# A change to a kernel

A Trainium2 kernel in raw Bass. Each change is traced through the code before it is run; then its result is given, and at the end why.

## The inputs

From the reference program:

~~~python
kernel_name = 'mk_recurrent_d1_jaxref_r8_0bddac'
_drawn_inputs = setup_inputs
def setup_inputs(seed: int=0):
    np.random.seed(seed)
    _w = jnp.asarray
    def _L0_attn_setup():
        import jax, jax.numpy as jnp
        import numpy as np
        DIM = 256
        HEADS = 32
        WINDOW = 8
        B = 4
        N = 197
        def _local_mask(w, n):
            i = jnp.arange(n)[:, None]
            j = jnp.arange(n)[None, :]
            d = jnp.abs(i - j).astype(jnp.float32)
            in_win = (j >= i - w) & (j < i + w)
            return jnp.where(in_win, (w - d / 2.0) / w, 0.0)
        key = jax.random.key(seed)
        k1, k2, k3, k4 = jax.random.split(key, 4)
        x = jax.random.normal(k1, (B, N, DIM), dtype=jnp.float32)
        qkv_w = jax.random.normal(k2, (3 * DIM, DIM), dtype=jnp.float32) * 0.02
        proj_w = jax.random.normal(k3, (DIM, DIM), dtype=jnp.float32) * 0.02
        proj_b = jax.random.normal(k4, (DIM,), dtype=jnp.float32) * 0.02
        return {'x': x, 'qkv_w': qkv_w, 'proj_w': proj_w, 'proj_b': proj_b}
    _L0_attn_in = _L0_attn_setup()
    def _L0_ffn_setup():
        import jax, jax.numpy as jnp
        import numpy as np
        SEQ, BS, D, F, E = (128, 2, 256, 256, 8)
        key = jax.random.key(seed)
        ks = jax.random.split(key, 8)
        s = 0.02
        return {'hidden_states': jax.random.normal(ks[0], (SEQ, BS, D), jnp.float32), 'router_w': jax.random.normal(ks[1], (D, E), jnp.float32) * s, 'gate_w': jax.random.normal(ks[2], (E, D, F), jnp.float32) * s, 'up_w': jax.random.normal(ks[3], (E, D, F), jnp.float32) * s, 'down_w': jax.random.normal(ks[4], (E, F, D), jnp.float32) * s, 'shared_gate_w': jax.random.normal(ks[5], (D, F), jnp.float32) * s, 'shared_up_w': jax.random.normal(ks[6], (D, F), jnp.float32) * s, 'shared_down_w': jax.random.normal(ks[7], (F, D), jnp.float32) * s}
    _L0_ffn_in = _L0_ffn_setup()
    _d = {'L0_attn_x': _L0_attn_in['x'], 'L0_attn_qkv_w': _L0_attn_in['qkv_w'], 'L0_attn_proj_w': _L0_attn_in['proj_w'], 'L0_attn_proj_b': _L0_attn_in['proj_b'], 'L0_ffn_router_w': _L0_ffn_in['router_w'], 'L0_ffn_gate_w': _L0_ffn_in['gate_w'], 'L0_ffn_up_w': _L0_ffn_in['up_w'], 'L0_ffn_down_w': _L0_ffn_in['down_w'], 'L0_ffn_shared_gate_w': _L0_ffn_in['shared_gate_w'], 'L0_ffn_shared_up_w': _L0_ffn_in['shared_up_w'], 'L0_ffn_shared_down_w': _L0_ffn_in['shared_down_w']}
    _x0 = _d['L0_attn_x']
    _d['L0_attn_x'] = jax.random.normal(jax.random.fold_in(jax.random.key(seed), 1), (8, 512, 256), dtype=_x0.dtype)
    del _x0
    return _d
def setup_inputs(seed=0):
    import zlib
    import numpy as np
    out = dict(_drawn_inputs(seed))
    spreads = {}
    factors = {'L0_attn_qkv_w': 8.0,
     'L0_attn_proj_w': 8.0,
     'L0_attn_proj_b': 8.0,
     'L0_ffn_router_w': 8.0,
     'L0_ffn_gate_w': 8.0,
     'L0_ffn_up_w': 8.0,
     'L0_ffn_down_w': 8.0,
     'L0_ffn_shared_gate_w': 8.0,
     'L0_ffn_shared_up_w': 8.0,
     'L0_ffn_shared_down_w': 8.0}
    for name, (base, spread) in spreads.items():
        noise = np.random.default_rng([zlib.crc32(name.encode()), seed]).standard_normal(out[name].shape)
        drawn = base * np.exp(spread * noise) if base else spread * noise
        out[name] = jnp.asarray(drawn.astype(out[name].dtype))
    for name, factor in factors.items():
        out[name] = (out[name] * factor).astype(out[name].dtype)
    return out
~~~

## The kernel

This version passes the check below. Parts that the changes do not touch are left out, as marked.

~~~python
from contextlib import ExitStack
import numpy as np
import concourse.bass as bass
from concourse import mybir
F32 = mybir.dt.float32
BF16 = mybir.dt.bfloat16
I32 = mybir.dt.int32
U32 = mybir.dt.uint32
ALU = mybir.AluOpType
ACT = mybir.ActivationFunctionType
AX = mybir.AxisListType.X
P = 128
BATCH, SEQ, C = 8, 512, 256
H, HD = 32, 8
WIN = 8
NTOK = BATCH * SEQ
T = NTOK // P
KC = C // P
E, F = 8, 256
NT = T + E - 1
NX = NT
EPS = 1e-5
NEG = -3e38
QB = 32
KW = QB + 2 * WIN - 1
KP = 64
HS = 4
G = H // HS
U = NTOK // (2 * QB)
UB = SEQ // (2 * QB)
HALF = 256
KH = HALF + 2 * WIN
NH = NTOK // HALF
UH = HALF // (2 * QB)
PADW = WIN + SEQ + 24
VC = HS * HD
VQ = C // HS
VW = VC + 1
VE = C + E
BW = G * KW
GROUPS = ((0, 4), (4, 12), (12, 20), (20, 28), (28, 32))
BT = SEQ // P
LN = ((0, BT), (BT, T))
SENDS = 4
ROUTE = BATCH
SENT = ROUTE + 2
SPS = 5
E0 = SENT + 8
NP = (NT + 1) // 2
EARLY = 4
MB = 4
CT = 2
NC = T // CT
LAST = U + 2
C_STEP = E0 + NP + 2
C_ID = 0
C_M = C_ID + P
C_BIAS = C_M + KW
C_HEAD = C_BIAS + C
C_STAY = C_HEAD + HS
C_TRI, C_ONE = C_STAY, C_STAY + P
C_FIRST = C_ONE + P
C_TILE = C_FIRST + E
C_MASK = C_TILE + NT
C_END = C_MASK + 6 * KW
def constants(bias):
# ... lines 67 to 78 left out
    key = np.arange(KW)[None, :]
    kinds = (band & (key >= WIN), band, band, band, band, band & (key < QB + WIN))
    c[:, C_MASK:] = np.concatenate([np.where(k, 0.0, NEG) for k in kinds], 1)
    return c
def block_of(n, i):
    return n // 2 * 4 + n % 2 + 2 * i
def mask_kind(n):
    return 0 if n % UB == 0 else 2 if n % UB == UB - 1 else 1
def first_key(n):
    return n // UB * PADW + block_of(n, 0) % (SEQ // QB) * QB
def pair_at(n, lag):
    p = n - E0 - lag
    return [i for i in (2 * p, 2 * p + 1) if 0 <= i < NX]
def jobs_of(n):
    if n == -1:
        return [("tp", 0), ("tp", 1), ("q", 0), ("k0", 0), ("k1", 0)]
    found = []
    h = n // UH + 1
    if h < NH and n % UH == 0:
        found += [("q", h), ("k0", h)]
    if h < NH and n % UH == 1:
        found.append(("k1", h))
    if 1 <= n < BATCH:
        found += [("tp", 2 * n), ("tp", 2 * n + 1)]
    if n == ROUTE:
        found.append(("cnt", 0))
    found += [("xc", i) for i in pair_at(n, 2)]
    found += [("xb", i) for i in pair_at(n, 1)]
    found += [("xa", i) for i in pair_at(n, 0)[:1]]
    if n < U and n % UB < 6:
        found.append((("sg", "su", "sg", "su", "sd", "sd")[n % UB], n))
    found += [("xa", i) for i in pair_at(n, 0)[1:]]
    if n < BATCH:
        found += [("v", t) for t in range(n * BT, n * BT + BT)]
    if n >= 4 and n % 2 == 0 and (n - 4) // 2 < T:
        found.append(("pr", (n - 4) // 2))
    return found
def silu_at(n):
    return [c for c in range(NC) if max(C_STEP + 1 + c, 2 * BT * (c // 2) + 5 + c % 2) == n]
def result_at(n):
    return [c for c in range(NC) if max(C_STEP + 2 + c, 4 * c + 6) == n]
ORDER = [job for n in range(-1, LAST + 1) for job in jobs_of(n)]
JOB = {job: k for k, job in enumerate(ORDER)}
def build(nc, x, wqkv_d, wproj_d, router_w, gate_w, up_w, down_w, sgate_w, sup_w, sdown_w,
          const, out, v_dram, xs_dram, ys_dram):
    ctx = ExitStack()
    with ctx:
        def sb(name, shape, dt=F32):
            return ctx.enter_context(nc.sbuf_tensor(name, shape, dt))
        def sem(name):
            return ctx.enter_context(nc.semaphore(name))
        X = sb("X", [P, T, C])
        xnT = sb("xnT", [P, BATCH, KC, PADW])
        SH0 = sb("SH0", [P, 4, C])
        qBD = [sb(f"qBD{i}", [P, KC, HALF // QB, HS, QB]) for i in range(2)]
        kBD = [sb(f"kBD{i}", [P, KC, HS, KH]) for i in range(2)]
        Sx = [sb(f"Sx{i}", [P, 2 * G, KP]) for i in range(3)]
        PTs = [sb(f"PTs{i}", [P, 2, KC, 2, P]) for i in range(2)]
        vS = [sb(f"vS{i}", [P, BT, VE]) for i in range(2)]
        VB = [sb(f"VB{i}", [P, 2, 2, HS, 2 * VW]) for i in range(2)]
        O = sb("O", [P, KC, 2, HS, HD])
        OT = [sb(f"OT{i}", [P, KC * 2, 2, QB]) for i in range(2)]
        mx = [sb(f"mx{i}", [P, 2 * G]) for i in range(3)]
        rs = [sb(f"rs{i}", [P, KC, 2, HS]) for i in range(2)]
        wqkv = sb("wqkv", [P, KC, 3 * C + E])
        wp = sb("wp", [P, KC, C])
        wsgu = sb("wsgu", [P, KC, 2 * F])
        wsdn = sb("wsdn", [P, KC, C])
        tg = sb("tg", [P, SEQ])
        ag = sb("ag", [P, SEQ])
        hTs = sb("hTs", [P, KC, SEQ])
        EB = sb("EB", [P, 2 * KC * 2 * F + 2 * KC * C])
        S0 = sb("S0", [P, EARLY, C])
        blank = sb("blank", [P, C])
        egu = EB[:, 0:2 * KC * 2 * F].rearrange("p (b k f) -> p b k f", b=2, k=KC)
        edn = EB[:, 2 * KC * 2 * F:].rearrange("p (b k c) -> p b k c", b=2, k=KC)
        stage = sb("stage", [P, 4, C])
        xT = sb("xT", [P, 2, KC, P])
        et = sb("et", [P, F])
        ea = sb("ea", [P, 2, F])
        ehT = sb("ehT", [P, 2, KC, P])
        yb = sb("yb", [P, 3, C])
        cst = sb("cst", [P, C_STAY])
        identb = sb("identb", [P, P], BF16)
        maskb = sb("maskb", [P, 6, HS, KW], BF16)
        slot = sb("slot", [P, T], U32)
        cnt = sb("cnt", [P, 5, E])
# ... lines 166 to 177 left out
        Y = [EB[:, i * CT * C:(i + 1) * CT * C] for i in range(3)]
        XR = [EB[:, (3 + i) * CT * C:(4 + i) * CT * C] for i in range(3)]
        ident = cst[:, C_ID:C_ID + P]
        mw = cst[:, C_M:C_M + KW]
        bias = cst[:, C_BIAS:C_BIAS + C]
        tri = rcst[:, C_TRI - C_STAY:C_TRI - C_STAY + P]
        ones = rcst[:, C_ONE - C_STAY:C_ONE - C_STAY + P]
        maskf = rcst[:, C_MASK - C_STAY:].rearrange("p (m k) -> p m k", m=6)
        psS = ctx.enter_context(nc.psum_tensor("psS", [P, 2, 512], F32))
        psV = ctx.enter_context(nc.psum_tensor("psV", [P, KC, 512], F32))
        psM = [ctx.enter_context(nc.psum_tensor(f"psM{i}", [P, 512], F32)) for i in range(MB)]
        def shared_rows(t):
            b, k = divmod(t, SEQ // P)
            rows = SH0 if b == 0 else xnT[:, b - 1].rearrange("p k c -> p (k c)")[:, 0:4 * C].rearrange("p (t c) -> p t c", c=C)
            return rows[:, k:k + CT, :]
        s_x = [sem(f"s_x{i}") for i in range(len(GROUPS))]
        s_const, s_wq, s_ws, s_wr, s_fill, s_zero, s_cast, s_one, s_pad = (
            sem("s_" + n) for n in ("const", "wq", "ws", "wr", "fill", "zero", "cast", "one", "pad"))
        s_dve, s_bn, s_var, s_sqrt = (sem("s_" + n) for n in ("dve", "bn", "var", "sqrt"))
        n_xn, n_xT, n_lgc = (sem("n_" + n) for n in ("xn", "xT", "lgc"))
        r_sc, r_tanh, r_sce, r_oh, r_cnt, r_slot, r_row, r_tab = (
            sem("r_" + n) for n in ("sc", "tanh", "sce", "oh", "cnt", "slot", "row", "tab"))
        r_scat = [sem(f"r_scat{i}") for i in range(SENDS)]
        m_full = [sem(f"m_full{i}") for i in range(MB)]
        a_qk, a_S, a_mul, a_max, a_sub, a_exp, a_PT, a_V, a_PV, a_rec, a_nrm, a_OT, a_s = (
            sem("a_" + n) for n in ("qk", "S", "mul", "max", "sub", "exp", "PT", "V", "PV", "rec", "nrm", "OT", "s"))
        x_v, x_vd = ([sem(f"x_{n}{i}") for i in range(2)] for n in ("v", "vd"))
        f_tg, f_ag, f_hT, f_sh = (sem("f_" + n) for n in ("tg", "ag", "hT", "sh"))
        b_in, b_wd, b_st = ([sem(f"b_{n}{i}") for i in range(k)] for n, k in (("in", 4), ("wd", 2), ("st", 3)))
        b_wg = [sem(f"b_wg{i}") for i in range(2)]
        b_xT, b_et, b_ea, b_hT, b_y = (sem("b_" + n) for n in ("xT", "et", "ea", "hT", "y"))
        d_y, d_x, d_st = ([sem(f"d_{n}{i}") for i in range(3)] for n in ("y", "x", "st"))
        d_z, d_t, d_w, d_g, d_o = (sem("d_" + n) for n in ("z", "t", "w", "g", "o"))
        x_tiles = x.rearrange("(t p) c -> p t c", p=P)
        out_v = out.rearrange("(t p) c -> p t c", p=P)
        def attended(t):
            return S0[:, t:t + 1, :] if t < EARLY else X[:, t:t + 1, :]
        def full(eng, job):
            eng.wait_ge(m_full[JOB[job] % MB], JOB[job] // MB + 1)
            return psM[JOB[job] % MB]
        def freed(eng, job):
            kind, i = job
            if kind in ("q", "k0", "k1"):
                eng.wait_ge(a_qk, 3 * i + ("q", "k0", "k1").index(kind) + 1)
            elif kind == "cnt":
                eng.wait_ge(r_cnt, 1)
            elif kind == "tp":
# ... lines 225 to 227 left out
            elif kind == "v":
                eng.wait_ge(a_V, i + 1)
            elif kind == "xb":
                eng.wait_ge(b_hT, i + 1)
# ... lines 232 to 239 left out
            else:
                eng.wait_ge(a_s, i + 1)
        block = ctx.enter_context(nc.Block())
        @block.sync
        def _(sp):
# ... lines 245 to 256 left out
            for lo, hi in ((0, WIN), (WIN + SEQ, PADW)):
                sp.dma_start(v_rows[lo:hi], blank[0:hi - lo, :].unsqueeze(1).broadcast_to([hi - lo, BATCH, C])).then_inc(s_pad, 16)
            sp.wait_ge(s_zero, 2)
            sp.wait_ge(s_one, 1)
            def fill(i):
                n_r = min(4, NT - 4 * i)
                sp.dma_start(xs_dram[i * 4 * P:(i * 4 + n_r) * P, :].rearrange("(p r) c -> p r c", r=n_r),
                             blank[:, :].unsqueeze(1).broadcast_to([P, n_r, C])).then_inc(s_fill, 16)
            def keep_v(b):
                sp.wait_ge(a_V, BT * (b + 1))
                at = b * PADW + WIN
                sp.dma_start(v_dram[at:at + SEQ, :].rearrange("(t p) c -> p t c", p=P), vS[b % 2][:, :, 0:C]).then_inc(x_vd[b % 2], 16)
            def spread_v(n):
                b = n // UB
                sp.wait_ge(x_vd[b % 2], 16 * (b // 2 + 1))
                if n == 0:
                    sp.wait_ge(s_pad, 16 * 2)
                if n >= 2:
                    sp.wait_ge(a_PV, n - 1)
                at = first_key(n)
                for h in range(HS):
                    sp.dma_start(VB[n % 2][QB * h:QB * h + QB, :, :, h, 1:1 + VQ].rearrange("p i k c -> p (i k) c"),
                                 v_dram[at:at + P, h * VQ:(h + 1) * VQ].rearrange("(a p) c -> p a c", p=QB)).then_inc(x_v[n % 2], 16)
            def expert(i):
                return sp.value_load(etabi[0:1, i:i + 1], min_val=0, max_val=E - 1)
            def load_weights(i):
                e = expert(i)
                if i >= 2:
                    full(sp, ("xb", i - 2))
                for w, c0 in ((gate_w, 0), (up_w, F)):
                    sp.dma_start(egu[:, i % 2, :, c0:c0 + F],
                                 w[bass.ds(e, 1)].rearrange("e (k p) f -> p (e k) f", p=P)).then_inc(b_wg[i % 2], 16)
            def load_down(i):
                e = expert(i)
                if i >= 2:
                    full(sp, ("xc", i - 2))
                sp.dma_start(edn[:, i % 2, :, :],
                             down_w[bass.ds(e, 1)].rearrange("e (k p) c -> p (e k) c", p=P)).then_inc(b_wd[i % 2], 16)
            def load_rows(i):
                if i >= 4:
                    full(sp, ("xa", i - 4))
                sp.dma_start(stage[:, i % 4, :], xs_dram[i * P:(i + 1) * P, :]).then_inc(b_in[i % 4], 16)
            def load_x(c):
                b = c % 3
                if c == 0:
                    full(sp, ("xc", NX - 1))
                if c >= 3:
                    sp.wait_ge(d_st[b], 16 * (c // 3))
                sp.dma_start(XR[b].rearrange("p (t c) -> p t c", t=CT), x_tiles[:, c * CT:(c + 1) * CT, :]).then_inc(d_x[b], 16)
            def store(c):
                b = c % 3
                sp.wait_ge(d_o, c + 1)
                sp.dma_start(out_v[:, c * CT:(c + 1) * CT, :], XR[b].rearrange("p (t c) -> p t c", t=CT)).then_inc(d_st[b], 16)
# ... lines 310 to 343 left out
        def _(pool):
# ... lines 345 to 356 left out
            nc.gpsimd.tensor_copy(identb[:, :], ident).then_inc(s_cast, 1)
            nc.gpsimd.tensor_copy(maskb[:, :, :, :], maskf.unsqueeze(2).broadcast_to([P, 6, HS, KW])).then_inc(s_cast, 1)
            def scatter(t):
                pool.wait_ge(r_row, t + 1)
                pool.indirect_dma_start(xs_dram, bass.IndirectOffsetOnAxis(ap=slot[:, t:t + 1], axis=0),
                                        X[:, t, :], None).then_inc(r_scat[t // (T // SENDS)], 16)
            def subtract(n):
                pool.wait_ge(a_max, n + 1)
                s = Sx[n % 3][:, :, 0:KW]
                nc.gpsimd.tensor_tensor(s, s, mx[n % 3][:, :].unsqueeze(2).broadcast_to([P, 2 * G, KW]),
                                        ALU.subtract).then_inc(a_sub, 1)
            def gather(c):
                b = c % 3
                if c == 0:
                    for k in range(3):
                        pool.wait_ge(b_st[k], 16 * len(range(k, NX, 3)))
                if c >= 3:
                    pool.wait_ge(d_w, c - 2)
                for k in range(CT):
                    t = c * CT + k
                    pool.indirect_dma_start(Y[b][:, k * C:(k + 1) * C], None, ys_dram,
                                            bass.IndirectOffsetOnAxis(ap=slot[:, t:t + 1], axis=0)).then_inc(d_y[b], 16)
            def combine(c):
                b = c % 3
                z = shared_rows(c * CT).rearrange("p t c -> p (t c)")
                pool.wait_ge(d_y[b], 16 * CT * (c // 3 + 1))
                pool.wait_ge(f_sh, c + 1)
                nc.gpsimd.tensor_tensor(z, Y[b], z, ALU.add).then_inc(d_z, 1)
# ... lines 385 to 402 left out
        def _(act):
            def copy(dst, src):
                return nc.scalar.activation(dst, src, ACT.Copy)
            def rows_of(k):
                ps = full(act, ("tp", k))
                if k == 0:
                    act.wait_ge(s_zero, 1)
                b, t = divmod(2 * k, BT)
                at = WIN + t * P
                copy(xnT[:, b, :, at:at + 2 * P], ps[:, :].rearrange("p (k c) -> p k c", k=KC)).then_inc(n_xT, 1)
            def qk_out(kind, h):
                ps = full(act, (kind, h))
                if h == 0:
                    act.wait_ge(s_zero, 2)
                if h >= 2:
                    act.wait_ge(a_S, UH * (h - 1))
                if kind == "q":
                    q = ps[:, :].rearrange("p (k b q) -> p k b q", k=KC, q=QB)
                    for i in range(HS):
                        last = nc.scalar.activation(qBD[h % 2][:, :, :, i, :], q, ACT.Copy, scale=cst[:, C_HEAD + i:C_HEAD + i + 1])
                else:
                    j = int(kind[1])
                    for i in range(HS):
                        rows = slice(32 * i, 32 * i + 32)
                        last = copy(kBD[h % 2][rows, j, i, :], ps[rows, 0:KH])
                last.then_inc(a_qk, 1)
            def exps(n):
                act.wait_ge(a_sub, n + 1)
                s = Sx[n % 3][:, :, 0:KW]
                nc.scalar.activation(s, s, ACT.Exp).then_inc(a_exp, 1)
            def v_out(t):
                ps, b = full(act, ("v", t)), t // BT
                if b >= 2:
                    act.wait_ge(x_vd[b % 2], 16 * (b // 2))
                    act.wait_ge(n_lgc, b - 1)
                copy(vS[b % 2][:, t % BT, :], ps[:, 0:VE]).then_inc(a_V, 1)
            def shared(kind, n):
                k, b = n % UB, n // UB
                ps = full(act, (kind, n))
                if kind == "sg":
                    g = 2 * b + k // 2
                    if g >= 1:
                        act.wait_ge(f_ag, g)
                    nc.scalar.activation(tg[:, :], ps[:, :], ACT.Tanh, scale=0.5).then_inc(f_tg, 1)
                if kind == "sd":
                    copy(shared_rows(b * 4 + (k - 4) * 2), ps[:, :].rearrange("p (t c) -> p t c", c=C)).then_inc(f_sh, 1)
            def x_out(i):
                ps = full(act, ("xa", i))
                if i >= 2:
                    full(act, ("xb", i - 2))
                copy(xT[:, i % 2, :, :], ps[:, 0:C].rearrange("p (k c) -> p k c", k=KC)).then_inc(b_xT, 1)
            def gate_out(i):
                ps = full(act, ("xb", i))
                if i >= 1:
                    act.wait_ge(b_ea, i)
                nc.scalar.activation(et[:, :], ps[:, 0:F], ACT.Tanh, scale=0.5).then_inc(b_et, 1)
            def y_out(i):
                ps = full(act, ("xc", i))
                if i >= 3:
                    act.wait_ge(b_st[i % 3], 16 * (i // 3))
                copy(yb[:, i % 3, :], ps[:, 0:C]).then_inc(b_y, 1)
                act.wait_ge(b_y, i + 1)
                act.dma_start(ys_dram[i * P:(i + 1) * P, :], yb[:, i % 3, :]).then_inc(b_st[i % 3], 16)
            def silu(c):
                act.wait_ge(d_z, c + 1)
                z = shared_rows(c * CT).rearrange("p t c -> p (t c)")
                nc.scalar.activation(Y[c % 3], z, ACT.Tanh, scale=0.5).then_inc(d_t, 1)
            def deviation(i):
                lo, hi = LN[i]
                act.wait_ge(s_var, i + 1)
                nc.scalar.activation(mv[:, 2, lo:hi], mv[:, 1, lo:hi], ACT.Sqrt).then_inc(s_sqrt, 1)
            deviation(0)
# ... lines 475 to 479 left out
            def score():
                act.wait_ge(r_sc, 1)
                nc.scalar.activation(mv[:, 5, :], mv[:, 4, :], ACT.Tanh, scale=0.5).then_inc(r_tanh, 1)
            def scale(t):
                if t == 0:
                    act.wait_ge(r_sce, 1)
                nc.scalar.activation(X[:, t, :], X[:, t, :], ACT.Copy, scale=mv[:, 7, t:t + 1]).then_inc(r_row, 1)
            for n in range(LAST + 1):
                if 1 <= n <= U:
                    exps(n - 1)
                for c in silu_at(n):
                    silu(c)
                for job in jobs_of(n):
                    if job[0] in ("q", "k0", "k1"):
                        qk_out(*job)
                    if job[0] == "tp":
                        rows_of(job[1])
                if n == ROUTE:
                    score()
                for t in range((n - SENT) * SPS, min((n - SENT + 1) * SPS, T)):
                    if t >= 0:
                        scale(t)
                for i in pair_at(n, 2)[:1]:
                    y_out(i)
                for i in pair_at(n, 2)[1:]:
                    y_out(i)
                for i in pair_at(n, 1):
                    gate_out(i)
                for i in pair_at(n, 0)[:1]:
                    x_out(i)
                for job in jobs_of(n):
                    if job[0] in ("sg", "sd"):
                        shared(*job)
                for i in pair_at(n, 0)[1:]:
                    x_out(i)
                for job in jobs_of(n):
                    if job[0] == "v":
                        v_out(job[1])
        @block.vector
        def _(dve):
            tt, ts, stt = nc.vector.tensor_tensor, nc.vector.tensor_scalar, nc.vector.scalar_tensor_tensor
            copy, reduce = nc.vector.tensor_copy, nc.vector.tensor_reduce
            done = [0]
            def step(ins):
                ins.then_inc(s_dve, 1)
                done[0] += 1
                dve.wait_ge(s_dve, done[0])
            def moments(i):
                dve.wait_ge(s_x[i], 16)
                for t in range(*GROUPS[i]):
                    nc.vector.bn_stats(stats[:, t:t + 1, :], X[:, t:t + 1, :]).then_inc(s_bn, 1)
            def variance(i):
                lo = slice(*LN[i])
                dve.wait_ge(s_bn, LN[i][1])
                me, m2e, mo, m2o = (stats[:, lo, k] for k in (1, 2, 4, 5))
                m = lambda k: mv[:, k, lo]
                tt(m(0), me, mo, ALU.add)
                tt(m(3), me, mo, ALU.subtract)
                step(tt(m(4), m2e, m2o, ALU.add))
                ts(m(0), m(0), 0.5, None, ALU.mult)
                step(tt(m(3), m(3), m(3), ALU.mult))
                step(ts(m(4), m(4), 1.0 / C, EPS, ALU.mult, ALU.add))
                step(ts(m(3), m(3), 0.25, None, ALU.mult))
                step(tt(m(1), m(3), m(4), ALU.add))
                copy(m(7), m(1)).then_inc(s_var, 1)
            def deviation(i):
                m = lambda k: mv[:, k, slice(*LN[i])]
                dve.wait_ge(s_sqrt, i + 1)
                step(nc.vector.reciprocal(m(3), m(2)))
                step(tt(m(3), m(3), m(1), ALU.mult))
                step(tt(m(3), m(3), m(2), ALU.add))
                step(ts(m(3), m(3), 0.5, None, ALU.mult))
                step(nc.vector.reciprocal(m(6), m(3)))
            def normalise(b):
                for t in range(b * BT, b * BT + BT):
                    ins = ts(X[:, t, :], X[:, t, :], mv[:, 0, t:t + 1], mv[:, 6, t:t + 1], ALU.subtract, ALU.mult)
                    if t % 2:
                        ins.then_inc(n_xn, 1)
            def logits(b):
                dve.wait_ge(a_V, BT * (b + 1))
                copy(lg[:, b * BT:(b + 1) * BT, :], vS[b % 2][:, :, C:VE]).then_inc(n_lgc, 1)
            v3 = lambda k: rt[:, k, :].rearrange("p (t e) -> p t e", e=E)
            def choose():
                dve.wait_ge(n_lgc, BATCH)
                step(reduce(mv[:, 4, :], lg[:, :, :], AX, ALU.max))
                copy(mv[:, 7, :], mv[:, 4, :]).then_inc(r_sc, 1)
                step(tt(v3(0), lg[:, :, :], mv[:, 4, :].unsqueeze(2).broadcast_to([P, T, E]), ALU.is_ge))
                first = rcst[:, C_FIRST - C_STAY:C_FIRST - C_STAY + E].unsqueeze(1).broadcast_to([P, T, E])
                step(tt(v3(0), v3(0), first, ALU.mult))
                step(reduce(mv[:, 3, :], v3(0), AX, ALU.max))
                tt(v3(1), first, mv[:, 3, :].unsqueeze(2).broadcast_to([P, T, E]), ALU.is_equal).then_inc(r_oh, 1)
            def score():
                dve.wait_ge(r_tanh, 1)
                ts(mv[:, 7, :], mv[:, 5, :], 0.5, 0.5, ALU.mult, ALU.add).then_inc(r_sce, 1)
            def rank():
                ps = full(dve, ("cnt", 0))
                copy(rt[:, 0, :], ps[:, 0:T * E])
                copy(rt[:, 2, :], ps[:, T * E:2 * T * E]).then_inc(r_cnt, 1)
                dve.wait_ge(r_cnt, 1)
                for e in range(E):
                    ins = nc.vector.tensor_tensor_scan(v3(3)[:, :, e], ones[:, 0:T], v3(2)[:, :, e], 0.0, ALU.mult, ALU.add)
                step(ins)
            def tiles_of():
                step(copy(cnt[:, 0, :], v3(3)[:, T - 1, :]))
                step(ts(cnt[:, 1, :], cnt[:, 0, :], float(P - 1), None, ALU.add))
                step(copy(cnti[:, :], cnt[:, 1, :]))
                step(ts(cnti[:, :], cnti[:, :], 7, None, ALU.arith_shift_right))
                step(copy(cnt[:, 2, :], cnti[:, :]))
                step(nc.vector.tensor_tensor_scan(cnt[:, 3, :], ones[:, 0:E], cnt[:, 2, :], 0.0, ALU.mult, ALU.add))
                step(tt(cnt[:, 4, :], cnt[:, 3, :], cnt[:, 2, :], ALU.subtract))
                step(ts(cnt[:, 4, :], cnt[:, 4, :], float(P), None, ALU.mult))
            def slots():
                step(tt(rt[:, 3, :], rt[:, 3, :], rt[:, 2, :], ALU.subtract))
                step(tt(rt[:, 3, :], rt[:, 3, :], rt[:, 0, :], ALU.add))
                step(tt(v3(3), v3(3), cnt[:, 4, :].unsqueeze(1).broadcast_to([P, T, E]), ALU.add))
                step(tt(rt[:, 3, :], rt[:, 3, :], rt[:, 1, :], ALU.mult))
                step(reduce(mv[:, 3, :], v3(3), AX, ALU.add))
                copy(slot[:, :], mv[:, 3, :]).then_inc(r_slot, 1)
            def table():
                step(tt(etab[:, :, :], rcst[:, C_TILE - C_STAY:C_TILE - C_STAY + NT].unsqueeze(2).broadcast_to([P, NT, E]),
                        cnt[:, 3, :].unsqueeze(1).broadcast_to([P, NT, E]), ALU.is_ge))
                step(reduce(etabs[:, :], etab[:, :, :], AX, ALU.add))
                step(ts(etabs[:, :], etabs[:, :], float(E - 1), None, ALU.min))
                copy(etabi[:, :], etabs[:, :]).then_inc(r_tab, 1)
            def weigh(n):
                dve.wait_ge(a_S, n + 1)
                if n == 0:
                    dve.wait_ge(s_zero, 2)
                if n >= 3:
                    dve.wait_ge(a_PT, n - 2)
                s = Sx[n % 3][:, :, :].rearrange("p (j g) k -> p j g k", j=KC)[:, :, :, 0:KW]
                tt(s, psS[:, :, 0:BW].rearrange("p j (g k) -> p j g k", k=KW),
                   mw.unsqueeze(1).unsqueeze(1).broadcast_to([P, 2, G, KW]), ALU.mult).then_inc(a_mul, 1)
            def largest(n):
                dve.wait_ge(a_mul, n + 1)
                if n >= 3:
                    dve.wait_ge(a_sub, n - 2)
                reduce(mx[n % 3][:, :], Sx[n % 3][:, :, 0:KW], AX, ALU.max).then_inc(a_max, 1)
            def gate(i):
                ps = full(dve, ("xb", i))
                dve.wait_ge(b_et, i + 1)
                if i >= 2:
                    dve.wait_ge(b_hT, i - 1)
                stt(ea[:, i % 2, :], et[:, :], 1.0, ps[:, 0:F], ALU.add, ALU.mult).then_inc(b_ea, 1)
            def gated(i):
                ps = full(dve, ("xb", i))
                if i >= 2:
                    full(dve, ("xc", i - 2))
                dve.wait_ge(b_ea, i + 1)
                stt(ehT[:, i % 2, :, :].rearrange("p k t -> p (k t)"), ea[:, i % 2, :], 0.5, ps[:, F:2 * F],
                    ALU.mult, ALU.mult).then_inc(b_hT, 1)
            def flipped(n):
                dve.wait_ge(a_exp, n + 1)
                if n >= 2:
                    dve.wait_ge(a_PV, n - 1)
                for k in range(2):
                    last = nc.vector.transpose(PTs[n % 2][:, k, :, :, :].rearrange("p j i (r q) -> p (j i r) q", q=QB),
                                               Sx[n % 3][:, :, k * QB:(k + 1) * QB])
                last.then_inc(a_PT, 1)
            def divide(n):
                dve.wait_ge(a_PV, n + 1)
                for j in range(KC):
                    sums = psV[:, j, j:j + 2 * HS * VW].rearrange("p (i c) -> p i c", c=VW)[:, :, VC * j]
                    ins = nc.vector.reciprocal(rs[n % 2][:, j, :, :].rearrange("p i s -> p (i s)"), sums)
                ins.then_inc(a_rec, 1)
                dve.wait_ge(a_rec, n + 1)
                if n >= 1:
                    dve.wait_ge(a_OT, n)
                v = psV[:, :, 1:1 + 2 * HS * VW].rearrange("p j (i c) -> p j i c", c=VW)
                inverse = rs[n % 2][:, :, :, :].rearrange("p j i s -> p j (i s)")
                o = O[:, :, :, :, :].rearrange("p j i s d -> p j (i s) d")
                for h in range(HS):
                    rows = slice(QB * h, QB * h + QB)
                    last = tt(o[rows], v[rows, :, :, HD * h:HD * h + HD],
                              inverse[rows].unsqueeze(3).broadcast_to([QB, KC, 8, HD]), ALU.mult)
                last.then_inc(a_nrm, 1)
            def turned(n):
                t = n // 2
                if t >= 2 and n % 2 == 0:
                    full(dve, ("pr", t - 2))
                dve.wait_ge(a_nrm, n + 1)
                nc.vector.transpose(OT[t % 2][:, :, n % 2, :], O[:, :, :, :, :].rearrange("p j i s d -> p (j i) (s d)")).then_inc(a_OT, 1)
            def shared(kind, n):
                b, c = n // UB, n % UB // 2
                ps = full(dve, (kind, n))
                if kind == "sg":
                    dve.wait_ge(f_tg, 2 * b + c + 1)
                    stt(ag[:, :], tg[:, :], 1.0, ps[:, :], ALU.add, ALU.mult).then_inc(f_ag, 1)
                else:
                    dve.wait_ge(f_ag, 2 * b + c + 1)
                    if b >= 1 and c == 0:
                        full(dve, ("sd", (b - 1) * UB + 5))
                    stt(hTs[:, c, :], ag[:, :], 0.5, ps[:, :], ALU.mult, ALU.mult).then_inc(f_hT, 1)
            def attention(t):
                ps = full(dve, ("pr", t))
                if t >= EARLY:
                    dve.wait_ge(r_scat[t // (T // SENDS)], 16 * (T // SENDS))
                tt(attended(t), ps[:, 0:C].unsqueeze(1), bias.unsqueeze(1), ALU.add).then_inc(a_s, 1)
            def silu(c):
                b = c % 3
                z = shared_rows(c * CT).rearrange("p t c -> p (t c)")
                dve.wait_ge(d_t, c + 1)
                stt(z, Y[b], 1.0, z, ALU.add, ALU.mult).then_inc(d_w, 1)
            def result(c):
                b, t = c % 3, CT * c
                s = (S0[:, t:t + CT, :] if t < EARLY else X[:, t:t + CT, :]).rearrange("p t c -> p (t c)")
                dve.wait_ge(a_s, CT * c + CT)
                dve.wait_ge(d_w, c + 1)
                stt(s, shared_rows(t).rearrange("p t c -> p (t c)"), 0.5, s, ALU.mult, ALU.mult).then_inc(d_g, 1)
                dve.wait_ge(d_x[b], 16 * (c // 3 + 1))
                dve.wait_ge(d_g, c + 1)
                tt(XR[b], s, XR[b], ALU.add).then_inc(d_o, 1)
            moments(0)
            variance(0)
# ... lines 694 to 698 left out
            for v in VB:
                for h in range(HS):
                    for c in (0, 2 * VW - 1):
                        ins = nc.vector.memset(v[QB * h:QB * h + QB, :, :, h, c:c + 1], 1.0)
            ins.then_inc(s_one, 1)
            for n in range(LAST + 1):
                if n < U:
                    weigh(n)
                    largest(n)
                if n == 0:
                    variance(1)
                    deviation(1)
                if n + 1 < BATCH:
                    normalise(n + 1)
                if n == ROUTE:
                    rank()
                    tiles_of()
                if n == ROUTE + 1:
                    score()
                    slots()
                if n == ROUTE + 2:
                    table()
                if 0 <= n - 1 < U:
                    flipped(n - 1)
                for i in pair_at(n, 1)[:1]:
                    gate(i)
                    gated(i)
                if 0 <= n - 2 < U:
                    divide(n - 2)
                    turned(n - 2)
                for i in pair_at(n, 1)[1:]:
                    gate(i)
                    gated(i)
                for job in jobs_of(n):
                    if job[0] in ("sg", "su"):
                        shared(*job)
                for c in silu_at(n):
                    silu(c)
                if n < BATCH:
                    logits(n)
                for job in jobs_of(n):
                    if job[0] == "pr":
                        attention(job[1])
                if n == ROUTE - 1:
                    choose()
                for c in result_at(n):
                    result(c)
        @block.tensor
        def _(pe):
            mm, flip = nc.tensor.matmul, nc.tensor.transpose
            def bank(job):
                if JOB[job] >= MB:
                    freed(pe, ORDER[JOB[job] - MB])
                return psM[JOB[job] % MB]
            def posted(last, job):
                last.then_inc(m_full[JOB[job] % MB], 1)
            def rows(k):
                ps = bank(("tp", k))
                pe.wait_ge(n_xn, k + 1)
                for kc in range(KC):
                    for i in range(2):
                        last = flip(ps[:, (2 * kc + i) * P:(2 * kc + i + 1) * P], X[:, 2 * k + i, kc * P:(kc + 1) * P], ident)
                posted(last, ("tp", k))
            def project(kind, h):
                ps = bank((kind, h))
                b, at = h // 2, h % 2 * HALF
                pe.wait_ge(n_xT, 2 * b + 2)
                if kind == "q":
                    for j in range(KC):
# ... lines 768 to 776 left out
            def scores(n):
                h, u = divmod(n, UH)
                if n == 0:
                    pe.wait_ge(s_cast, 2)
                if n >= 1:
                    pe.wait_ge(a_mul, n)
                if u == 0:
                    pe.wait_ge(a_qk, 3 * h + 3)
                kind = 2 * mask_kind(n)
                for j in range(KC):
                    mm(psS[:, j, 0:BW], identb[:, :], maskb[:, kind:kind + 2, :, :].rearrange("p i r k -> p (i r k)"),
                       start=True, stop=False)
                    for i in range(2):
                        k = block_of(n, i) % (HALF // QB)
                        last = mm(psS[:, j, i * HS * KW:(i + 1) * HS * KW], qBD[h % 2][:, j, k, :, :].rearrange("p s q -> p (s q)"),
                                  kBD[h % 2][:, j, :, k * QB:k * QB + KW], start=False, stop=i == 1)
                last.then_inc(a_S, 1)
            def values(t):
                ps, b = bank(("v", t)), t // BT
                at = WIN + t % BT * P
                pe.wait_ge(n_xT, 2 * b + 2)
                if t == 0:
                    pe.wait_ge(s_wr, 16)
                for kc in range(KC):
                    last = mm(ps[:, 0:VE], xnT[:, b, kc, at:at + P], wqkv[:, kc, 2 * C:3 * C + E], start=kc == 0, stop=kc == KC - 1)
                posted(last, ("v", t))
            def weighted(n):
                pe.wait_ge(a_PT, n + 1)
                pe.wait_ge(x_v[n % 2], 16 * HS * (n // 2 + 1))
                if n == 0:
                    pe.wait_ge(s_one, 1)
                if n >= 1:
                    pe.wait_ge(a_nrm, n)
                for j in range(KC):
                    for i in range(2):
                        at = j + i * HS * VW
                        for k in range(2):
                            last = mm(psV[:, j, at:at + HS * VW], PTs[n % 2][:, k, j, i, :],
                                      VB[n % 2][:, i, k, :, VW * j:VW * j + VW], start=k == 0, stop=k == 1)
                last.then_inc(a_PV, 1)
            def output(t):
                ps = bank(("pr", t))
                pe.wait_ge(a_OT, 2 * t + 2)
                for j in range(KC):
                    last = mm(ps[:, 0:C], OT[t % 2][:, 2 * j:2 * j + 2, :, :].rearrange("p i a q -> p (i a q)"), wp[:, j, :],
                              start=j == 0, stop=j == KC - 1)
                posted(last, ("pr", t))
            def shared(kind, n):
                b, k = divmod(n, UB)
                ps = bank((kind, n))
                if n == 0:
                    pe.wait_ge(s_ws, 16 * 4)
                if kind == "sd":
                    pe.wait_ge(f_hT, 2 * b + 2)
                    for i in range(2):
                        at = ((k - 4) * 2 + i) * P
                        for fc in range(KC):
                            last = mm(ps[:, i * C:(i + 1) * C], hTs[:, fc, at:at + P], wsdn[:, fc, :],
                                      start=fc == 0, stop=fc == KC - 1)
                else:
                    at = k // 2 * P + (F if kind == "su" else 0)
                    for kc in range(KC):
                        last = mm(ps[:, :], wsgu[:, kc, at:at + P], xnT[:, b, kc, WIN:WIN + SEQ],
                                  start=kc == 0, stop=kc == KC - 1)
                posted(last, (kind, n))
            def counts():
                ps = bank(("cnt", 0))
                pe.wait_ge(r_oh, 1)
                mm(ps[:, 0:T * E], tri, rt[:, 1, :], start=True, stop=True)
                posted(mm(ps[:, T * E:2 * T * E], ones, rt[:, 1, :], start=True, stop=True), ("cnt", 0))
            def expert_rows(i):
                ps = bank(("xa", i))
                pe.wait_ge(b_in[i % 4], 16 * (i // 4 + 1))
                for kc in range(KC):
                    last = flip(ps[:, kc * P:(kc + 1) * P], stage[:, i % 4, kc * P:(kc + 1) * P], ident)
                posted(last, ("xa", i))
            def expert_up(i):
                ps = bank(("xb", i))
                pe.wait_ge(b_xT, i + 1)
                pe.wait_ge(b_wg[i % 2], 32 * (i // 2 + 1))
                for f in range(2 * F // P):
                    for kc in range(KC):
                        last = mm(ps[:, f * P:(f + 1) * P], egu[:, i % 2, kc, f * P:(f + 1) * P], xT[:, i % 2, kc, :],
                                  start=kc == 0, stop=kc == KC - 1)
                posted(last, ("xb", i))
            def expert_down(i):
                ps = bank(("xc", i))
                pe.wait_ge(b_hT, i + 1)
                pe.wait_ge(b_wd[i % 2], 16 * (i // 2 + 1))
                for fc in range(KC):
                    last = mm(ps[:, 0:C], ehT[:, i % 2, fc, :], edn[:, i % 2, fc, :], start=fc == 0, stop=fc == KC - 1)
                posted(last, ("xc", i))
            pe.wait_ge(s_const, 16 * 2)
            rows(0)
            rows(1)
            pe.wait_ge(s_wq, 16)
            for kind in ("q", "k0", "k1"):
                project(kind, 0)
# ... lines 875 to 906 left out
_INS = ["L0_attn_x", "L0_attn_qkv_w", "L0_attn_proj_w", "L0_ffn_router_w", "L0_ffn_gate_w",
        "L0_ffn_up_w", "L0_ffn_down_w", "L0_ffn_shared_gate_w", "L0_ffn_shared_up_w", "L0_ffn_shared_down_w"]
def laid_out(name, a):
    if name == "L0_attn_x":
        return a.reshape(BATCH * SEQ, C)
    if name == "L0_attn_qkv_w":
        w = a.T
        values = w[:, 2 * C:].reshape(C, KC, HS, HS, HD).transpose(0, 3, 1, 2, 4).reshape(C, C)
        return np.concatenate([w[:, 0:2 * C], values], 1)
    if name == "L0_attn_proj_w":
        return a.T.reshape(KC, P, C).transpose(1, 0, 2)
    return a
def kernel(**inputs):
# ... lines 920 to 924 left out
    for name in _INS:
        a = _np.ascontiguousarray(laid_out(name, _np.asarray(inputs[name])))
        arrays["in_" + name] = a
        args.append(nc.dram_tensor("in_" + name, a.shape, F32, kind="ExternalInput").ap())
    arrays["const"] = constants(_np.asarray(inputs["L0_attn_proj_b"]))
    args.append(nc.dram_tensor("const", (P, C_END), F32, kind="ExternalInput").ap())
    args.append(nc.dram_tensor("out_0", (BATCH * SEQ, C), F32, kind="ExternalOutput").ap())
    for name, shape in (("v_dram", (BATCH * PADW, C)), ("xs_dram", (NT * P, C)), ("ys_dram", (NT * P, C))):
        args.append(nc.dram_tensor(name, shape, F32, kind="Internal").ap())
# ... lines 934 to 937 left out
~~~

## The check

Each version is built for the chip and then run in the instruction-level simulator with its race detector on. The run must end, and the outputs must be finite and agree with the reference within bounds. A version can fail by a data race, a semaphore race, a deadlock, NaN or inf, wrong values, a read of memory that it has not written, or a refusal by the build. The simulator fills memory that was never written with NaN and refuses most reads of bytes that still belong to an earlier tile.

## Change 1, to the kernel above

~~~diff
--- before.py
+++ after.py
@@ -136,6 +136,7 @@
         PTs = [sb(f"PTs{i}", [P, 2, KC, 2, P]) for i in range(2)]
         vS = [sb(f"vS{i}", [P, BT, VE]) for i in range(2)]
         VB = [sb(f"VB{i}", [P, 2, 2, HS, 2 * VW]) for i in range(2)]
+        Or = sb("Or", [P, KC, 2, HS, HD])
         O = sb("O", [P, KC, 2, HS, HD])
         OT = [sb(f"OT{i}", [P, KC * 2, 2, QB]) for i in range(2)]
         mx = [sb(f"mx{i}", [P, 2 * G]) for i in range(3)]
@@ -199,8 +200,8 @@
             sem("r_" + n) for n in ("sc", "tanh", "sce", "oh", "cnt", "slot", "row", "tab"))
         r_scat = [sem(f"r_scat{i}") for i in range(SENDS)]
         m_full = [sem(f"m_full{i}") for i in range(MB)]
-        a_qk, a_S, a_mul, a_max, a_sub, a_exp, a_PT, a_V, a_PV, a_rec, a_nrm, a_OT, a_s = (
-            sem("a_" + n) for n in ("qk", "S", "mul", "max", "sub", "exp", "PT", "V", "PV", "rec", "nrm", "OT", "s"))
+        a_qk, a_S, a_mul, a_max, a_sub, a_exp, a_PT, a_V, a_PV, a_O, a_rec, a_nrm, a_OT, a_s = (
+            sem("a_" + n) for n in ("qk", "S", "mul", "max", "sub", "exp", "PT", "V", "PV", "O", "rec", "nrm", "OT", "s"))
         x_v, x_vd = ([sem(f"x_{n}{i}") for i in range(2)] for n in ("v", "vd"))
         f_tg, f_ag, f_hT, f_sh = (sem("f_" + n) for n in ("tg", "ag", "hT", "sh"))
         b_in, b_wd, b_st = ([sem(f"b_{n}{i}") for i in range(k)] for n, k in (("in", 4), ("wd", 2), ("st", 3)))
@@ -430,6 +431,16 @@
                 act.wait_ge(a_sub, n + 1)
                 s = Sx[n % 3][:, :, 0:KW]
                 nc.scalar.activation(s, s, ACT.Exp).then_inc(a_exp, 1)
+            def o_out(n):
+                act.wait_ge(a_PV, n + 1)
+                if n >= 1:
+                    act.wait_ge(a_nrm, n)
+                v = psV[:, :, 1:1 + 2 * HS * VW].rearrange("p j (i c) -> p j i c", c=VW)
+                o = Or[:, :, :, :, :].rearrange("p j i s d -> p j (i s) d")
+                for h in range(HS):
+                    rows = slice(QB * h, QB * h + QB)
+                    last = copy(o[rows], v[rows, :, :, HD * h:HD * h + HD])
+                last.then_inc(a_O, 1)
             def v_out(t):
                 ps, b = full(act, ("v", t)), t // BT
                 if b >= 2:
@@ -503,7 +514,11 @@
                     y_out(i)
                 for i in pair_at(n, 2)[1:]:
                     y_out(i)
-                for i in pair_at(n, 1):
+                for i in pair_at(n, 1)[:1]:
+                    gate_out(i)
+                if 0 <= n - 2 < U:
+                    o_out(n - 2)
+                for i in pair_at(n, 1)[1:]:
                     gate_out(i)
                 for i in pair_at(n, 0)[:1]:
                     x_out(i)
@@ -643,16 +658,12 @@
                     ins = nc.vector.reciprocal(rs[n % 2][:, j, :, :].rearrange("p i s -> p (i s)"), sums)
                 ins.then_inc(a_rec, 1)
                 dve.wait_ge(a_rec, n + 1)
+                dve.wait_ge(a_O, n + 1)
                 if n >= 1:
                     dve.wait_ge(a_OT, n)
-                v = psV[:, :, 1:1 + 2 * HS * VW].rearrange("p j (i c) -> p j i c", c=VW)
-                inverse = rs[n % 2][:, :, :, :].rearrange("p j i s -> p j (i s)")
-                o = O[:, :, :, :, :].rearrange("p j i s d -> p j (i s) d")
-                for h in range(HS):
-                    rows = slice(QB * h, QB * h + QB)
-                    last = tt(o[rows], v[rows, :, :, HD * h:HD * h + HD],
-                              inverse[rows].unsqueeze(3).broadcast_to([QB, KC, 8, HD]), ALU.mult)
-                last.then_inc(a_nrm, 1)
+                inverse = rs[n % 2][:, :, :, :].rearrange("p j i s -> p (j i s)").unsqueeze(2).broadcast_to([P, 2 * G, HD])
+                tt(O[:, :, :, :, :].rearrange("p j i s d -> p (j i s) d"), Or[:, :, :, :, :].rearrange("p j i s d -> p (j i s) d"),
+                   inverse, ALU.mult).then_inc(a_nrm, 1)
             def turned(n):
                 t = n // 2
                 if t >= 2 and n % 2 == 0:
@@ -806,7 +817,8 @@
                 if n == 0:
                     pe.wait_ge(s_one, 1)
                 if n >= 1:
-                    pe.wait_ge(a_nrm, n)
+                    pe.wait_ge(a_O, n)
+                    pe.wait_ge(a_rec, n)
                 for j in range(KC):
                     for i in range(2):
                         at = j + i * HS * VW
~~~

### Trace

1. The hunks, in order.
   - SBUF gains `Or`, [P, KC, 2, HS, HD] in F32: 2·2·4·8·4 = 512 bytes per partition.
   - One new semaphore, `a_O`, sits in a 14-name tuple with 14 strings.
   - ScalarE gains `o_out(n)`. It takes a view of `psV` columns 1 to 264 of both banks, copies from it into `Or` and increments `a_O`.
   - The ACT loop calls `o_out(n - 2)` between the first and second `gate_out`.
   - `divide(n)` on VectorE waits on `a_O`. It drops four quadrant multiplies from PSUM for one multiply from `Or`.
   - `weighted(n)` on TensorE waits on `a_O` and `a_rec` in place of `a_nrm`.

2. Names and semaphore count. "PV","O","rec" lines up with `a_PV, a_O, a_rec`. The printed semaphores come to about 89 of the 256 on the core, of which some are reserved, so that closes.

3. Space. The printed tensors can be added.
   - X 32768, xnT 34816, SH0 4096, qBD 16384, kBD 17408, Sx 12288, PTs 8192, vS 8448 and VB 8448 give 142848.
   - O 512, OT 2048, mx 192, rs 128, wqkv 6208, wp 2048, wsgu 4096, wsdn 2048, tg, ag and hTs 8192, and EB 12288 bring it to 180608.
   - S0 4096, blank 1024, stage 4096, xT 2048, et 1024, ea 2048, ehT 2048, yb 3072, cst 1740, identb 256, maskb 2256, slot 128 and cnt 160 bring it to 204604.
   - `Or` makes 205116, against about 212992 usable. Lines 166 to 177 (mv, lg, rt, rcst and others, some perhaps views of other buffers) are left out, so the total cannot be formed. A residual risk remains.

4. Shapes in `o_out`. `v` splits 264 columns into 8 groups of 33. For j=0, `at` = 0 and VB columns 0 to 32 put the sum at column 0 and the values at 1 to 32. For j=1, `at` = 1 and VB columns 33 to 65 put the values at 1 to 32 and the sum at 33. A view starting at column 1 therefore has values at c = 0 to 31 in both cases. With h=3 the slice is c = 24 to 31, partitions 96 to 127. Source and target are both [32, 2, 8, 8]. ScalarE may read PSUM and write SBUF in F32. The four copies cover all 128 partitions of `Or`, so every byte has a writer before the multiply.

5. The new multiply. `rs` flattens to 2·2·4 = 16 = 2·G and broadcasts to [128, 16, 8]. `O` and `Or` flatten to the same shape in the same (j, i, s) order. The product is the same values times inverses as before. Both inputs are in SBUF and start at partition 0, so the Trainium skill's different-quadrant hang on the Vector engine does not arise.

6. Reuse of `Or`. `o_out(1)` waits for `a_nrm` ≥ 1, which the multiply of n=0 raises after reading `Or`. The multiply of n=1 waits for `a_O` ≥ 2. For n=63 the values are 63 and 64. `a_O` rides the last of four copies on one FIFO engine. `a_O` has one incrementing instruction per n, so a wait cannot be met by a different increment.

7. Reuse of `rs` and `O`. `rs[n % 2]` is rewritten two trips later, after the multiply of n-1 has gone through its `a_O` and `a_OT` waits; reaching `o_out(n-1)` completion requires `a_nrm` ≥ n-1, so the multiply of n-2 had completed. `O` is guarded by `dve.wait_ge(a_OT, n)`. `turned(n)` still waits for `a_nrm` ≥ n+1.

8. Overwriting `psV`. Does dropping `a_nrm` let TensorE write too early? `weighted(1)` needs `a_O` ≥ 1 (values read) and `a_rec` ≥ 1. The two reciprocals are the only other readers, and the later one carries `a_rec`. Writes against reads are ordered.

9. Deadlock. At step 2 ACT waits in `o_out(0)` for `weighted(0)`, which needs transposes, V loads, pads and the memsets behind `s_one`, all from earlier work. The PE loop is left out, but it can be bounded.
   - At a full expert step the jobs are xc, xc, xb, xb, xa, sg, xa, pr. The first xa needs the bank of the first xc (`y_out`, before `o_out`). The second xa needs the first xb (`gated`, before `divide`). pr needs the second xb, whose `gated` already followed `divide`, so the passing order must have `weighted` before pr.
   - At step 2 the jobs are tp, tp, sg, v, v, v, v. The last v reuses sg's bank, whose last reader is VectorE after `divide`, so `weighted` precedes that v too.
   - At step 4, sd's bank is wanted only by the last v, again behind `weighted` if the loop is uniform. ACT's `shared` after `o_out` then causes no cycle.

   Earlier ACT waits at step n such as `a_sub`, xc, first xb and `b_ea` are fed by DVE work of step n-1 (for `a_sub` through GpSimd's `subtract`) or PE work. `divide` waiting on `a_O` needs these. No cycle is visible.

10. Two engines on one PSUM bank. `divide(0)` does `dve.wait_ge(a_PV, n + 1)` and then `reciprocal(rs..., sums)` from `psV[:, j, ...]` over all 128 partitions. `o_out(0)` does `act.wait_ge(a_PV, n + 1)` and then copies from `psV` banks 0 and 1. Is either held for the other? The DVE wait on `a_O` comes after both reciprocals. ACT waits on `a_nrm` ≥ n, which concerns the previous trip, and never on `a_rec` for n+1. Both are released by the same increment of `a_PV`, and nothing orders them.

11. Weight of that pair. Both are reads, so no bytes are lost by ordinary dependence rules. However, the Trainium skill's page on PSUM says ScalarE and VectorE reads at the same bank and 32-partition quadrant collide, reads against reads included, with wrong reader data. With h=0 ACT is on quadrant 0 of both banks while the j=0 reciprocal covers quadrants 0 to 3 of bank 0. Disjoint columns do not help.

12. Do other printed places have the same form? `gate(i)` reads the xb bank after `b_et`, and `shared("sg")` reads after `f_tg`. `logits` takes its columns from `vS`, not from the v bank. In these places the two readers are kept apart, so step 10 introduces a pair of a new kind, repeated on 64 trips.

13. Weighing. Arithmetic, reuse of `Or`, overwriting of `psV` and progress all close. The unordered ACT and DVE reads of the two `psV` banks remain, first met at n=0 in step 2. The doubt is whether the race detector counts read against read, and space is a smaller doubt. The forecast is a PSUM bank conflict between `o_out` and the reciprocals of `divide`.

Verdict before the run: it fails with a data race (chance of passing: 42 in 100).

### Result

The version failed with a data race.

~~~text
PsumBankConflict: PSUM bank conflict (core 0): Activation READ(psV) and the earlier DVE READ(psV) both use PSUM bank 2, partitions 0-31, and nothing orders them: the earlier instruction is DVE instruction #107 and engine Activation is only synchronized with DVE instructions through #97.
Prior Instruction I-3932 : DVE Reciprocal wait:S[a_PV]>=1 out=[dt.float32@rs0_set:[[16, 128], [1, 8]]] in=[dt.float32@psV_set:[[1024, 128], [33, 8]]] 
Current Instruction I-2337 : ACT Activation wait:S[a_PV]>=1 out=[dt.float32@Or_set:[[128, 32], [1, 128]]] in=[dt.float32@psV_set+1:[[1024, 32], [512, 2], [33, 8], [1, 8]], 0, 1, 0] func=ActivationFunctionType.Copy 
~~~

## Trying a fix

Steps 10 and 11 found it: DVE Reciprocal #107 and the Activation copy, both released by `a_PV` >= 1, read PSUM bank 2, partitions 0-31. A repair must separate them; taking the `a_O` wait before the reciprocals does so without a new cross-engine dependence.

~~~diff
--- before.py
+++ after.py
@@ -654,4 +654,5 @@
             def divide(n):
                 dve.wait_ge(a_PV, n + 1)
+                dve.wait_ge(a_O, n + 1)
                 for j in range(KC):
                     sums = psV[:, j, j:j + 2 * HS * VW].rearrange("p (i c) -> p i c", c=VW)[:, :, VC * j]
@@ -659,5 +660,4 @@
                 ins.then_inc(a_rec, 1)
                 dve.wait_ge(a_rec, n + 1)
-                dve.wait_ge(a_O, n + 1)
                 if n >= 1:
                     dve.wait_ge(a_OT, n)
~~~

Each `reciprocal` now follows the last copy of `o_out(n)`, and `o_out(n + 1)` follows `a_nrm` >= n + 1, so the two readers alternate. `weighted` still waits for both. The copies need no `a_rec` of their own trip, so the earlier wait closes no cycle. No count or space changes. What remains is a fault hidden behind this first one, perhaps in a left-out loop, which seems unlikely. Chance of passing: 90 in 100.

The patched version passed the check.

The run bears out the forecast: with both reciprocals behind `a_O`, the conflict is gone and no other fault shows. The patch cures the fault; it was not run on a chip. It gives up the overlap of the reciprocals with the copies, even in different banks or quadrants. `weighted` keeps its `a_O` wait, now implied by `a_rec`. The printed lines show no other place to mend.

## Why change 1 failed

The deciding rule is the one in the Trainium skill's PSUM page: two engines may not access one bank and 32-partition quadrant at once, reads included. Before the change the reciprocals and the multiplies from `psV` were all on VectorE, so no second engine read it. On a chip an overlap raises `PSUM_COLLISION` and mostly gives readers wrong data. Harm there depends on timing and was not run.

The trace in hindsight. The forecast was right. Steps 10 and 11 decided it, and they hold. The result settles step 13's doubt whether the detector counts two reads, since the message names a READ on each engine. The build got far enough to run, and the patched version keeps `Or`, which settles the space left open in step 3. Step 9 rested on the left-out PE loop and `freed`; the patched version ran to its end with `o_out` and `divide` in the same places in their loops.

To carry over. When a PSUM read moves from VectorE to ScalarE, list the reads of that bank that stay on VectorE and check that a semaphore orders the two engines in each 32-partition quadrant, even where both only read and the columns differ.
